# A change to a kernel

A Trainium2 kernel in raw Bass. Each change is traced through the code before it is run; then its result is given, and at the end why.

## The inputs

From the reference program:

~~~python
kernel_name = 'mk_adaln_attn_ffn_d2_seqx_r8_71c9fd'
~~~

The reference program's inputs, by name, type and shape:

~~~text
x: float32 [64, 32, 512]
itok_B_78_3631: int32 [64]
itok_B_0_4: int32 [64]
itok_B_6_15: int32 [64]
itok_B_0_7: int32 [64]
L0_cond_log_dt: float32 [32]
L0_cond_C: float32 [32, 64, 2]
L0_cond_log_A_real: float32 [32, 64]
L0_cond_A_imag: float32 [32, 64]
L0_cond_D: float32 [32]
L0_attn_wq: float32 [512, 6144]
L0_attn_wkv: float32 [512, 8256]
L0_attn_wo: float32 [4096, 512]
L0_cond2_weight: float32 [512, 512]
L0_cond2_bias: float32 [512]
L0_cond2_lora_A: float32 [5, 512, 32]
L0_cond2_lora_B: float32 [512, 32]
L0_ffn_w_gate: float32 [8, 170, 64]
L0_ffn_w_up: float32 [8, 170, 64]
L0_ffn_w_down: float32 [8, 64, 170]
L1_cond_base_weight: float32 [512, 512]
L1_cond_base_bias: float32 [512]
L1_cond_lora_A_w: float32 [32, 16, 512]
L1_cond_lora_B_w: float32 [32, 512, 16]
L1_attn_bv_q: float32 [4, 128]
L1_attn_bv_k: float32 [4, 128]
L1_attn_bv_v: float32 [4, 128]
L1_cond2_W: float32 [512, 512]
L1_cond2_Wr: float32 [8, 512]
L1_cond2_A: float32 [8, 16, 512]
L1_cond2_B: float32 [8, 512, 16]
L1_ffn_W_base: float32 [512, 512]
L1_ffn_b_base: float32 [512]
L1_ffn_W_router: float32 [8, 512]
L1_ffn_b_router: float32 [8]
L1_ffn_lora_A: float32 [8, 512, 16]
L1_ffn_lora_B: float32 [8, 16, 512]
~~~

## The kernel

This version passes the check below. Parts that the changes do not touch are left out, as marked.

~~~python
from contextlib import ExitStack
import numpy as np
import concourse.bass as bass
from concourse import mybir
F32 = mybir.dt.float32
F32R = mybir.dt.float32r
I32 = mybir.dt.int32
U32 = mybir.dt.uint32
ACT = mybir.ActivationFunctionType
ALU = mybir.AluOpType
AX_X = mybir.AxisListType.X
P = 128
BATCH, SEQ, DIM = 64, 32, 512
TOK = BATCH * SEQ
KC = DIM // P
TT = 512
NT = TOK // TT
SUBS = TT // P
BPT = TT // SEQ
HEADS, DH, DQ = 32, 128, 192
GH = 2
# ... lines 22 to 26 left out
LI, LJ = 16, 32
# ... lines 28 to 30 left out
HT = -(-HID // P)
# ... lines 32 to 35 left out
LAB, LR = 5, 32
ADA, AR = 32, 16
ABATCH = P // AR
# ... lines 39 to 45 stand in the diff
NEG = -1e30
MAGIC = 12582912.0
# ... lines 48 to 61 left out
def constant_table():
# ... lines 63 to 76 left out
    fields = {
# ... lines 78 to 83 left out
        "ident": np.eye(P),
        "ones": np.ones((P, P)),
        "labeler": np.stack([p // LR, np.full(P, P // LR)], 1),
        "own_batch": (p // AR)[:, None] == np.arange(BPT)[None] % ABATCH,
# ... lines 88 to 93 stand in the diff
    at, n = {}, 0
    for name, a in fields.items():
# ... lines 96 to 109 stand in the diff
    ctx = ExitStack()
    with ctx:
        def sb(stack, name, shape, dt=F32):
            return stack.enter_context(nc.sbuf_tensor(name, shape, dt))
        def sem(stack, name):
            return stack.enter_context(nc.semaphore(name))
        def overlaid(stack, name, shape):
            with nc.sbuf_tensor(f"{name}_f32", shape, F32) as plain:
                pass
            return plain, sb(stack, name, shape, F32R)
        resid = sb(ctx, "resid", [P, KC, TOK])
# ... lines 121 to 126 stand in the diff
        def mm3(pe, out, w, x, start, stop):
            pe.matmul(out, w[0], x[0], start=start, stop=False)
            pe.matmul(out, w[0], x[1], start=False, stop=False)
            return pe.matmul(out, w[1], x[0], start=False, stop=stop)
        later = {
# ... lines 132 to 134 left out
            "rows": sb(ctx, "gather_rows", [P, BATCH // ABATCH], U32),
            "lang": sb(ctx, "lang", [P, TOK // P, NE]),
            "rows_now": sb(ctx, "rows_now", [P, AGROUPS], U32),
# ... lines 138 to 144 stand in the diff
        s4d_and_convolution(nc, t, sb, sem, const, consts, resid, psum, kernel_rows, later, hw, v_tok)
        attention(nc, t, sb, sem, overlaid, const, mm3, resid, psum, kept_raw, kept, hw, v_tok)
        attn.close()
        later["ranks_raw"], later["ranks"] = overlaid(ctx, "ranks", [P, 4, TT])
        octonion_ffn(nc, t, sb, sem, overlaid, const, mm3, resid, psum, kept_raw, kept, later)
        layer_one(nc, t, sb, sem, const, mm3, resid, psum, kept_raw, kept, later)
def wait_apart(engine, semaphore, value, passed):
    engine.wait_ge(semaphore, value)
    engine.sem_inc(passed, 1)
def chained(engine, semaphore):
    n = [0]
    def then(ins):
        n[0] += 1
        ins.then_inc(semaphore, 1)
        engine.wait_ge(semaphore, n[0])
    def tt(out, a, b, op):
        then(engine.tensor_tensor(out, a, b, op))
# ... lines 162 to 164 left out
        then(engine.scalar_tensor_tensor(out=out, in0=a, scalar=s, in1=b, op0=op0, op1=op1))
# ... lines 166 to 181 left out
def s4d_and_convolution(nc, t, sb, sem, const, consts, resid, psum, kernel_rows, later, hw, v_tok):
    ctx = ExitStack()
    with ctx:
        NW = 2 * LI + LJ
        HALF = SEQ // 2
        NB = 4
        PB, NCB = TT // (KC * BATCH), 4
# ... lines 189 to 200 left out
        left = sb(ctx, "left", [P, SEQ, LI])
        right = sb(ctx, "right", [P, SEQ, LJ])
        skip = sb(ctx, "skip", [LI, SEQ * LJ])
        rows = sb(ctx, "rows", [LI, SEQ * LJ])
# ... lines 205 to 219 left out
        overlapping = bass.AP(tensor=kernel_rows.tensor, offset=0, ap=[[RROW, SEQ], [1, P], [1, DIM]])
        base = theta[:].rearrange("p h n -> p (h n)")[:, 0:3 * OCT * OH * OD // P].rearrange("p (w n) -> p w n", w=3)
        ids_i = sb(ctx, "ids_i", [P, ID_COLS], I32)
        ids = sb(ctx, "ids", [P, ID_COLS])
# ... lines 224 to 234 stand in the diff
            for c in range(KC):
                sp.dma_start(resid[:, c, :], t["xT"][c * P:(c + 1) * P, :]).then_inc(x_in, 16)
# ... lines 237 to 242 left out
            def store_rows(half):
                sp.wait_ge(rows_ready, half + 1)
# ... lines 245 to 254 left out
                    load_hankel(it * NB + b, b)
            store_rows(0)
# ... lines 257 to 262 stand in the diff
            sp.dma_start(base, t["oct_base"]).then_inc(later_in, 16)
            store_rows(1)
            load_four(HALF // NB - 1)
# ... lines 266 to 271 stand in the diff
            def per_lag(a, n):
                return a.unsqueeze(2).broadcast_to([P, a.shape[1], n])
            def per_position(a, n=HALF):
                return a.unsqueeze(1).broadcast_to([P, n, a.shape[1]])
# ... lines 276 to 312 left out
            def factors(half):
                part = slice(half * HALF, (half + 1) * HALF)
                dve.wait_ge(trig_done, half + 2)
# ... lines 316 to 319 left out
                tt(tn, theta[:, part, LI:2 * LI], per_lag(cti[:, part], LI), ALU.mult)
                tt(lf, lf, tn, ALU.add)
                tt(lf, lf, mag[:, part, 0:LI], ALU.mult)
                dve.sem_inc(factors_ready, 1)
# ... lines 324 to 330 stand in the diff
                    dve.wait_ge(conv_done, it * NCB + (k + 1))
                    at = bass.ds(it * (PB * NCB) + k * PB, PB)
                    y = psum[:, k, :].rearrange("p (s c b) -> p s c b", s=PB, c=KC)
                    for half, (dst, sem_done) in enumerate(((y0[:, :, :, at], y_first),
# ... lines 335 to 363 left out
            then(dve.tensor_copy(later["rows"][:], rows_f))
# ... lines 365 to 379 left out
        def _(act):
# ... lines 381 to 383 left out
            act.activation(mag[:], mag[:], ACT.Exp).then_inc(mag_done, 1)
            def sines(half):
# ... lines 386 to 392 stand in the diff
        def _(pool):
            then, tt, ts, _ = chained(pool, pool_step)
# ... lines 395 to 430 left out
        @block.tensor
        def _(pe):
# ... lines 433 to 439 stand in the diff
                for k in range(NCB):
                    pe.wait_ge(bank_free, it * NCB + (k + 1))
                    for s in range(PB):
                        h = k * PB + s
                        pe.wait_ge(hankel_in[h % NB], it * (16 * PB * NCB // NB) + 16 * (h // NB + 1))
                        for d in range(KC):
# ... lines 446 to 448 left out
                            mm = pe.matmul(psum[:, k, a:a + n * BATCH], hankel[:, h % NB, (KC - 1 - d) * P:(KC - d) * P],
                                           u.rearrange("p c b s -> p c (b s)"), start=(d == 0), stop=(d == KC - 1))
# ... lines 451 to 458 stand in the diff
                convolve(it)
            pe.wait_ge(sums_ready, 1)
            pe.matmul(psum[:, 4, 0:3], const("ones"), ffn[:, 4:7], start=True, stop=True).then_inc(sums_done, 1)
            pe.matmul(psum[:, 4, 4:16], const("ones"), l1[:, 32:44], start=True, stop=True).then_inc(sums_done, 1)
# ... lines 463 to 467 left out
VCOLS = 2 * GH * DH
# ... lines 469 to 480 left out
        self.raw = sb(stack, "raw", [P, 3, KC * 2 * DH])
        self.kept_raw, self.kept = kept_raw, kept
        self.raw_in = [sem(stack, f"raw_in{i}") for i in range(3)]
# ... lines 484 to 495 left out
    def part(self, kind, j, low, plain=False):
# ... lines 497 to 503 left out
    def high(self, act, it, kind, js, fresh=False):
# ... lines 505 to 516 left out
    def sums(self, pool, it, kind, ks, fresh=False):
# ... lines 518 to 547 left out
    def first_low(self, pool, it, kind, fresh=False):
# ... lines 549 to 551 left out
    def last_low(self, pool, it, kind, fresh=False):
# ... lines 553 to 556 left out
        kind = f"H{k}"
        (p, _), = self.landed(0, kind)
        before = {"H0": it * 35, "H1": it * 35 + 7, "H2": it * 35 + 28, "H3": it * 35 + 35}[kind]
# ... lines 560 to 564 left out
        for half, p in ((0, 2), (1, 0)):
# ... lines 566 to 570 left out
    ctx = ExitStack()
# ... lines 572 to 830 left out
                def then(ins):
                    n[0] += 1
                    ins.then_inc(soft_step, 1)
                    dve.wait_ge(soft_step, sm * NSOFT + n[0])
# ... lines 835 to 1149 left out
    now, raw = later["rows_now"], later["ranks_raw"]
    pool.tensor_copy(now[:], later["rows"][:, bass.ds(tile * AGROUPS, AGROUPS)]).then_inc(later["rows_copied"], 1)
# ... lines 1152 to 1157 left out
def octonion_ffn(nc, t, sb, sem, overlaid, const, mm3, resid, psum, kept_raw, kept, later):
    ctx = ExitStack()
    with ctx:
# ... lines 1161 to 1164 left out
        small, label_mask = later["ffn"], later["label_mask"]
        x_hi, x_lo = (sb(ctx, n, [P, KC, TT], F32R) for n in ("x_hi", "x_lo"))
# ... lines 1167 to 1169 left out
        rank, fifth, rank_lo, rank_hi = ranks_raw[:, 0, :], ranks_raw[0:2 * LR, 1, :], ranks[:, 0, :], ranks[:, 2, :]
# ... lines 1171 to 1178 left out
        x_used, x_hi_done, x_ready = sem(ctx, "x_used"), sem(ctx, "x_hi_done"), sem(ctx, "x_ready")
# ... lines 1180 to 1185 left out
        raw_in = sem(ctx, "l1_raw_in")
        passed = sem(ctx, "ffn_passed")
        A_OFF, B_OFF = KC * DIM, KC * DIM + KC * LAB * LR
        LINKS = 2 * len(TERN)
        RUNS = [TERN[k][1] // (OH if k < 2 else OD) for k in range(len(TERN))]
        def c2(off, n=P):
# ... lines 1192 to 1199 left out
        def cols(a, c, tile):
            return a[:, c, bass.ds(tile * TT, TT)]
        s_gate, s_up, s_down = small[:, 10:11], small[:, 11:12], small[:, 12:13]
        with nc.Block() as block:
            @block.sync
            def _(sp):
# ... lines 1206 to 1211 left out
                with sp.Fori(1, NT) as tile:
                    for k in range(len(TERN)):
                        sp.wait_ge(tern_ready, tile * len(TERN) + (k + 1 - len(TERN)))
# ... lines 1215 to 1223 stand in the diff
                    wait_apart(act, x_used, tile * KC + (c + 1), passed)
                    act.activation(x_hi[:, c, :], cols(resid, c, tile), ACT.Copy).then_inc(x_hi_done, 1)
                def z_high(tile, c):
                    if c == 0:
                        wait_apart(act, up_done, tile * HT, passed)
                    act.activation(z_hi[:, c, :], cols(zf, c, tile), ACT.Copy).then_inc(z_hi_done, 1)
                def ranks_high(tile):
                    act.wait_ge(masked, tile * 3 + 3)
                    act.activation(rank_hi, rank, ACT.Copy).then_inc(rank_hi_done, 1)
                def save_z(tile):
                    for m in range(KC):
                        wait_apart(act, z_done, tile * KC + (m + 1), passed)
                        act.activation(cols(zf, m, tile), psum[:, 4 + m, :], ACT.Identity,
                                       bias=small[:, m:m + 1]).then_inc(z_saved, 1)
# ... lines 1238 to 1314 left out
                    def mine(k, rows):
                        return label_mask[0:rows, k, bass.ds(tile * BPT, BPT)].unsqueeze(2).broadcast_to([rows, BPT, SEQ])
# ... lines 1317 to 1362 left out
            def _(pe):
# ... lines 1364 to 1388 left out
                with pe.Fori(0, NT) as tile:
# ... lines 1390 to 1402 left out
                    def down_product(h):
# ... lines 1404 to 1408 left out
                        for m in range(KC):
                            if h == 0:
                                pe.wait_ge(down_free, tile * KC + (m + 1))
                            wt = down[0:r, h * DIM + m * P:h * DIM + (m + 1) * P]
                            pe.matmul(psum[:, 4 + m, :], wt, h_hi[0:r, h % 3, :], start=(h == 0), stop=False)
                            mm = pe.matmul(psum[:, 4 + m, :], wt, h_lo[0:r, h % 3, :], start=False, stop=(h == HT - 1))
# ... lines 1415 to 1423 left out
def layer_one(nc, t, sb, sem, const, mm3, resid, psum, kept_raw, kept, later):
    NM = 2
    ctx = ExitStack()
    with ctx:
        w_raw, w_lo = kept_raw, kept
        w_hi = sb(ctx, "w1_hi", [P, L1_COLS], F32R)
        x_hi, x_lo = (sb(ctx, n, [P, KC, TT], F32R) for n in ("x1_hi", "x1_lo"))
# ... lines 1431 to 1442 stand in the diff
        gat = sb(ctx, "gat", [P, 12, SUBS * NE])
        gat_i = sb(ctx, "gat_i", [P, SUBS * NE], U32)
        spread = sb(ctx, "spread", [P, SUBS, NE, ER])
        l1_hi_done, l1_ready, prep_step = sem(ctx, "l1_hi_done"), sem(ctx, "l1_ready"), sem(ctx, "prep_step")
        l1_pool_ready = sem(ctx, "l1_pool_ready")
# ... lines 1448 to 1450 left out
        x_used, x0_ready = sem(ctx, "x1_used"), sem(ctx, "x0_ready")
        x_hi_done, x_ready = sem(ctx, "x1_hi_done"), sem(ctx, "x1_ready")
# ... lines 1453 to 1456 left out
        rows_done, rows_saved = sem(ctx, "rows_done"), sem(ctx, "rows_saved")
        turned, tok_done, s_done, sig_done, att_done = (
# ... lines 1459 to 1476 stand in the diff
                sp.sem_inc(wide_free, 1)
                with sp.Fori(0, NT) as tile:
                    for m in range(KC):
                        sp.wait_ge(out_ready, tile * KC + (KC + m + 1))
                        sp.dma_start(t["out"][m * P:(m + 1) * P, bass.ds(tile * TT, TT)], wide[:, m, :]).then_inc(out_stored, 16)
# ... lines 1482 to 1484 left out
            def _(pool):
                def low_parts(tile):
                    for c in range(KC):
                        pool.wait_ge(x_hi_done, tile * 2 * KC + (c + 1))
                        pool.tensor_tensor(x_lo[:, c, :], mine(tile, c), x_hi[:, c, :].bitcast(F32),
                                           ALU.subtract).then_inc(x0_ready, 1)
                    pool.wait_ge(b_hi_done, tile + 1)
                    pool.tensor_tensor(b_lo[:], b_raw, b_hi[:].bitcast(F32), ALU.subtract).then_inc(b_ready, 1)
# ... lines 1493 to 1498 left out
                for k, (a, b) in enumerate(L1_PIECES[1:]):
                    pool.wait_ge(prep_step, k + 1)
                    pool.tensor_tensor(w_lo[:, a:b], w_raw[:, a:b], w_hi[:, a:b].bitcast(F32),
# ... lines 1502 to 1509 stand in the diff
                    next_gather(tile)
                low_parts(NT - 1)
            @block.scalar
            def _(act):
                def x_high(tile, c):
                    wait_apart(act, x_used, tile * KC + (c + 1), act_passed)
                    act.activation(x_hi[:, c, :], mine(tile, c), ACT.Copy).then_inc(x_hi_done, 1)
                def later_high(k):
                    a, b = L1_PIECES[k]
                    act.activation(w_hi[:, a:b], w_raw[:, a:b], ACT.Copy).then_inc(prep_step, 1)
                def work(tile, first=False):
                    act.activation(probe[:], const("count")[:, 0:1], ACT.Sigmoid).then_inc(table_kept, 1)
# ... lines 1522 to 1534 left out
                    for m in range(KC):
# ... lines 1536 to 1538 left out
                        act.activation(wide[:, m, :], psum[:, 4 + m, :], ACT.Identity,
                                       bias=small[:, m:m + 1]).then_inc(wide_done, 1)
                    for m in range(KC):
                        act.wait_ge(turned, tile * KC + (m + 1))
                        act.activation(tok[:, m, :], psum[:, m % 2, :], ACT.Copy).then_inc(tok_done, 1)
                        act.wait_ge(s_done, tile * KC + (m + 1))
                        act.activation(att[:, m, :], psum[:, 2 + m % 2, :], ACT.Sigmoid,
                                       scale=SCALE1).then_inc(sig_done, 1)
# ... lines 1547 to 1566 stand in the diff
                    x_high(0, c)
# ... lines 1568 to 1576 left out
            def _(dve):
                def gate_chain(tile, first):
                    k = [0]
                    def then(*several):
                        for ins in several:
                            k[0] += 1
                            ins.then_inc(gate_step, 1)
                        dve.wait_ge(gate_step, tile * (NG + NS) + (first + k[0]))
                    return then, k
                def g(i, n=NE):
                    return gat[:, i, 0:SUBS * n].rearrange("p (s e) -> p s e", s=SUBS)
                def per(a):
                    return a.unsqueeze(2).broadcast_to([P, SUBS, NE])
                def row(a):
                    return a.unsqueeze(1).broadcast_to([P, SUBS, NE])
                def tt(then, out, a, b, op):
                    then(dve.tensor_tensor(out, a, b, op))
                def top2_gates(tile):
# ... lines 1595 to 1601 stand in the diff
                    then(*[dve.max(top[:, s, :], lg[:, s, :]) for s in range(SUBS)])
                    dve.sem_inc(dve_passed, 1)
                    then(*[dve.max_index(gat_i[:, s * NE:(s + 1) * NE], top[:, s, :], lg[:, s, :]) for s in range(SUBS)])
                    then(dve.tensor_copy(g(6), gat_i[:].rearrange("p (s e) -> p s e", s=SUBS)))
                    e2, w1, w2 = gat[:, 2, 0:SUBS], gat[:, 3, 0:SUBS], gat[:, 3, SUBS:2 * SUBS]
                    tt(then, e2, top[:, :, 1], top[:, :, 0], ALU.subtract)
                    dve.wait_ge(e_done, tile + 1)
                    then(dve.tensor_scalar(w2, e2, 2.0, None, ALU.mult))
                    then(dve.tensor_scalar(w1, e2, -2.0, 2.0, ALU.mult, ALU.add))
                    tt(then, hot, row(const("iota")), per(g(6)[:, :, 0]), ALU.is_equal)
                    tt(then, gates, hot, per(w1), ALU.mult)
                    tt(then, hot, row(const("iota")), per(g(6)[:, :, 1]), ALU.is_equal)
                    tt(then, hot, hot, per(w2), ALU.mult)
# ... lines 1615 to 1626 stand in the diff
                    src = srt
                    for d, dst in ((1, cum), (2, alt), (4, cum)):
# ... lines 1629 to 1643 stand in the diff
                def mask_att(dve, tile, m):
# ... lines 1645 to 1649 left out
                def add_attention(tile, m):
                    dve.wait_ge(pv_done, tile * KC + (m + 1))
                    dve.scalar_tensor_tensor(out=mine(tile, m), in0=psum[:, 4 + m, :], scalar=small[:, 12 + m:13 + m],
                                             in1=mine(tile, m), op0=ALU.mult, op1=ALU.add).then_inc(resid_done, 1)
# ... lines 1654 to 1658 left out
                for c in range(KC):
                    at = slice(c * DIM, (c + 1) * DIM)
                    dve.wait_ge(l1_hi_done, c + 1)
                    dve.tensor_tensor(w_lo[:, at], w_raw[:, at], w_hi[:, at].bitcast(F32), ALU.subtract).then_inc(l1_ready, 1)
                def adapter_ranks(tile):
# ... lines 1664 to 1673 left out
                    dve.tensor_tensor(r_lo[:], rank, r_hi[:].bitcast(F32), ALU.subtract).then_inc(r_ready, 1)
                with dve.Fori(0, NT) as tile:
# ... lines 1676 to 1684 left out
                    for m in range(1, KC):
# ... lines 1686 to 1714 stand in the diff
                    return x_hi[:, c, :], x_lo[:, c, :]
                pe.sem_inc(x_used, KC)
                with pe.Fori(0, NT) as tile:
                    def base(c):
                        pe.wait_ge(x0_ready, tile * KC + (c + 1))
                        pe.wait_ge(l1_ready, c + 1)
                        for m in range(KC):
                            if c == 0:
                                pe.wait_ge(out_ready, tile * KC + (m + 1))
                            mm3(pe, psum[:, 4 + m, :], wt("Wc", c * DIM + m * P), xs(c), c == 0, False)
                    GT = TT // AGROUPS
                    pe.wait_ge(gathered, tile * GATHERED + GATHERED)
                    for g in range(AGROUPS):
                        for c in range(KC):
                            tr = pe.transpose(psum[:, g, c * P:(c + 1) * P], a_raw[:, g, c * P:(c + 1) * P], const("ident"))
# ... lines 1730 to 1733 left out
                    for g in range(AGROUPS):
                        pe.wait_ge(a_ready, tile * AGROUPS + (g + 1))
                        cols = slice(g * GT, (g + 1) * GT)
                        for c in range(KC):
                            mm = mm3(pe, psum[:, 2, cols], (a_hi[:, g, c * P:(c + 1) * P], a_lo[:, g, c * P:(c + 1) * P]),
# ... lines 1739 to 1744 left out
                    for m in range(KC):
                        for g in range(AGROUPS):
                            cols = slice(g * GT, (g + 1) * GT)
                            mm = mm3(pe, psum[:, 4 + m, cols], (b_hi[:, g, m * P:(m + 1) * P], b_lo[:, g, m * P:(m + 1) * P]),
                                     (r_hi[:, cols], r_lo[:, cols]), False, g == AGROUPS - 1)
                        mm.then_inc(base_done, 1)
                    def turn_and_score(m):
# ... lines 1752 to 1755 left out
                        for i in range(SUBS):
                            tr = pe.transpose(psum[:, m % 2, i * P:(i + 1) * P], wide[:, m, i * P:(i + 1) * P], const("ident"))
                        tr.then_inc(turned, 1)
                        pe.wait_ge(bound_done, tile * KC + (m + 1))
                        for i in range(SUBS):
                            cols = slice(i * P, (i + 1) * P)
                            mm = pe.matmul(psum[:, 2 + m % 2, cols], bound[:, m, cols], wide[:, m, cols], start=True, stop=True)
                        mm.then_inc(s_done, 1)
                    def attend(m):
                        pe.wait_ge(tok_done, tile * KC + (m + 1))
                        pe.wait_ge(att_done, tile * KC + (m + 1))
                        for i in range(SUBS):
                            cols = slice(i * P, (i + 1) * P)
                            mm = pe.matmul(psum[:, 4 + m, cols], tok[:, m, cols], att[:, m, cols], start=True, stop=True)
                        mm.then_inc(pv_done, 1)
                    for m in range(KC):
                        turn_and_score(m)
                        if m >= 2:
# ... lines 1774 to 1818 stand in the diff
    a = {k: np.asarray(v) for k, v in inputs.items()}
    f32 = np.float32
    def chunks(w, width=None):
        return w.reshape(KC, P, -1).transpose(1, 0, 2).reshape(P, -1)
    def flipped(w):
        return w.reshape(KC, P, -1)[:, ::-1].reshape(KC * P, -1)
    def both(w):
        return np.concatenate([w.T, w.T], 0)
    arrays = {}
# ... lines 1828 to 1832 left out
    skip = np.zeros((LI, SEQ, LJ), f32)
# ... lines 1834 to 1852 left out
    j_of, _ = octonion_table()
# ... lines 1854 to 1858 left out
    dn = dn.reshape(NT, HTP // NT, P, DIM).transpose(0, 2, 1, 3).reshape(NT, P, -1)
    arrays["oct_w"] = np.concatenate(gate_up + [dn], 2)
    arrays["ada_a"] = a["L1_cond_lora_A_w"].reshape(ADA * AR, DIM)
# ... lines 1862 to 1875 stand in the diff
    small[:, 20:24], small[:, 24:28], small[:, 28:32] = (a[f"L1_attn_bv_{n}"].T for n in "qkv")
    arrays["l1_small"] = small
    arrays["router_bias"] = np.broadcast_to(a["L1_ffn_b_router"], (P, NE))
# ... lines 1879 to 1892 left out
~~~

## The check

Each version is built for the chip and then run in the instruction-level simulator with its race detector on. The run must end, and the outputs must be finite and agree with the reference within bounds. A version can fail by a data race, a semaphore race, a deadlock, NaN or inf, wrong values, a read of memory that it has not written, or a refusal by the build. The simulator fills memory that was never written with NaN and refuses most reads of bytes that still belong to an earlier tile. The race detector takes semaphore waits and drains, with what follows from them, as order. Queue order serves between TensorE's matmuls and transposes, except in the row-tile case below; on another engine it does not order a compute instruction's write after an earlier compute instruction's read, whatever the distance. It also counts as data races, when nothing orders them, two engines on one PSUM bank and 32-partition quadrant, reads included; two matmuls from different row tiles of one tiling mode into one bank and quadrant; and two Pool instructions in which different Q7 cores both read or both write the same 16 partitions, the cores being counted from each operand's start partition. A wait on an engine's compute instruction covers its earlier compute instructions. Most reads of SBUF or PSUM bytes last written under another tensor's name are refused, padding included.

## Change 1, to the kernel above

~~~diff
--- before.py
+++ after.py
@@ -39,7 +39,7 @@
 AGROUPS = BPT // ABATCH
 GATHERED = 16 * 2 * AGROUPS
 NE, ER = 8, 16
-LOGITS_AT, GATES_AT = 3, 11
+LOGITS_AT, GATES_AT, RANKS_AT = 2, 8, 12
 ID_COLS = BATCH + BATCH // ABATCH + TOK // P
 SCALE0 = float(DQ) ** -0.5
 SCALE1 = float(P) ** -0.5 * 4.0
@@ -88,6 +88,7 @@
         "adapter_rank": (p % AR)[:, None],
         "iota": np.broadcast_to(np.arange(NE), (P, NE)),
         "count": np.broadcast_to(1 + np.arange(NE), (P, NE)),
+        "per_count": np.broadcast_to(1.0 / (1 + np.arange(NE)), (P, NE)),
         "sign_up": sign_up.reshape(P, -1),
         "sign_down": sign_down.reshape(P, -1),
     }
@@ -96,14 +97,17 @@
         at[name] = (n, n + a.shape[1])
         n += a.shape[1]
     return np.concatenate(list(fields.values()), 1).astype(np.float32), at
-L1_BLOCKS = [("Wc", KC * DIM), ("W2", KC * DIM), ("Wf", KC * DIM), ("A2", KC * P), ("B2", DIM),
-             ("Af", KC * P), ("Bf", DIM), ("R2", KC * NE), ("Rf", KC * NE)]
+CW = DIM + P + NE
+CL = DIM + P
+CROWS = KC + 1
+L1_BLOCKS = [("Wc", KC * DIM), ("CC", CROWS * CW), ("A2", KC * P), ("Bf", DIM), ("R2", KC * NE)]
 L1_AT, _n = {}, 0
 for _name, _w in L1_BLOCKS:
     L1_AT[_name] = _n
     _n += _w
 L1_COLS = _n
-L1_PIECES = [(a, min(a + KC * DIM, L1_COLS)) for a in range(0, L1_COLS, KC * DIM)]
+KEPT_COLS = 8256
+L1_PIECES = [(0, KC * DIM), (KC * DIM, 2 * KC * DIM), (2 * KC * DIM, L1_COLS)]
 C2_COLS = KC * DIM + KC * LAB * LR + DIM
 def build_program(nc, t):
     _, CONST = constant_table()
@@ -121,6 +125,7 @@
         consts = sb(ctx, "consts", [P, t["consts"].shape[1]])
         psum = ctx.enter_context(nc.psum_tensor("psum", [P, 8, TT], F32))
         kernel_rows = nc.dram_tensor("kernel_rows", [SEQ, RROW], F32, kind="Internal").ap()
+        t["l1_comp"] = nc.dram_tensor("l1_comp", [P, CROWS * CW], F32, kind="Internal").ap()
         def const(name):
             a, b = CONST[name]
             return consts[:, a:b]
@@ -138,7 +143,7 @@
             "rows_copied": sem(ctx, "rows_copied"), "gathered": sem(ctx, "gathered"),
             "passed": sem(ctx, "gather_passed"),
         }
-        kept_raw, kept = overlaid(ctx, "kept", [P, L1_COLS])
+        kept_raw, kept = overlaid(ctx, "kept", [P, KEPT_COLS])
         attn = ctx.enter_context(ExitStack())
         hw = HeadWeights(attn, sb, sem, overlaid, kept_raw, kept)
         v_tok = sb(attn, "v_tok", [P, 2, 2, SUBS, GH * DH])
@@ -224,11 +229,26 @@
         ffn, l1 = later["ffn"], later["l1"]
         later_in = sem(ctx, "later_in")
         sums_ready, sums_done = sem(ctx, "sums_ready"), sem(ctx, "sums_done")
+        comp_in = [sem(ctx, f"comp_in{c}") for c in range(KC)]
+        comp_done, comp_copied, comp_stored = sem(ctx, "comp_done"), sem(ctx, "comp_copied"), sem(ctx, "comp_stored")
+        kept_f = hw.kept_raw
+        def comp_part(c, off, n):
+            at = c * (CW + CL) + off
+            return kept_f[:, at:at + n]
+        def comp_stage(i):
+            at = KC * (CW + CL) + i * CW if i < KC else 0
+            return kept_f[:, at:at + CW]
+        def comp_banks(i):
+            wide_bank = (0, 1, 2, 6, 7)[i]
+            bank, at = (3, i * (CW - DIM)) if i < 3 else (5, (i - 3) * (CW - DIM))
+            return psum[:, wide_bank, :], psum[:, bank, at:at + CW - DIM]
         block = ctx.enter_context(nc.Block())
         @block.sync
         def _(sp):
             sp.dma_start(prm[:], t["s4d"]).then_inc(prm_in, 16)
             sp.dma_start(consts[:], t["consts"]).then_inc(const_in, 16)
+            for c in range(KC):
+                sp.dma_start(comp_part(c, 0, CW + CL), t["comp_w"][c]).then_inc(comp_in[c], 16)
             sp.dma_start(skip[:], t["skip"]).then_inc(params_in, 16)
             sp.dma_start(lensi[:], t["lengths"]).then_inc(params_in, 16)
             sp.dma_start(kernel_rows[:, DIM:RROW], t["zeros"]).then_inc(rows_stored, 16)
@@ -257,6 +277,9 @@
             sp.wait_ge(rows_stored, 32)
             for b in range(NB):
                 load_hankel(b, b)
+            for i in range(CROWS):
+                sp.wait_ge(comp_copied, 2 * (i + 1))
+                sp.dma_start(t["l1_comp"][:, i * CW:(i + 1) * CW], comp_stage(i)).then_inc(comp_stored, 16)
             with sp.Fori(1, HALF // NB - 1) as it:
                 load_four(it)
             sp.wait_ge(factors_ready, 2)
@@ -266,6 +289,7 @@
             sp.wait_ge(rows_stored, 48)
             with sp.Fori(HALF // NB, SEQ // NB) as it:
                 load_four(it)
+            sp.wait_ge(comp_stored, 16 * CROWS)
         @block.vector
         def _(dve):
             then, tt, ts, stt = chained(dve, step)
@@ -324,7 +348,7 @@
             def kernels(half):
                 dve.wait_ge(kernels_done, half + 1)
                 cols = slice(half * HALF * LJ, (half + 1) * HALF * LJ)
-                tt(rows[:, cols], psum[0:LI, 5 + half, :], skip[:, cols], ALU.add)
+                tt(rows[:, cols], psum[0:LI, 4 + half, :], skip[:, cols], ALU.add)
                 dve.sem_inc(rows_ready, 1)
             def mask_turn(it):
                 for k in range(NCB):
@@ -386,7 +410,14 @@
                 part = slice(half * HALF, (half + 1) * HALF)
                 act.wait_ge(trig_ready, half + 1)
                 act.activation(theta[:, part, :], theta[:, part, :], ACT.Sin).then_inc(trig_done, 1)
+            def composite_out(i):
+                act.wait_ge(comp_done, i + 1)
+                wide_part, narrow_part = comp_banks(i)
+                act.activation(comp_stage(i)[:, 0:DIM], wide_part, ACT.Copy).then_inc(comp_copied, 1)
+                act.activation(comp_stage(i)[:, DIM:], narrow_part, ACT.Copy).then_inc(comp_copied, 1)
             sines(0)
+            for i in range(CROWS):
+                composite_out(i)
             sines(1)
             hw.high(act, 0, "H0", range(7), fresh=True)
         @block.gpsimd
@@ -433,7 +464,7 @@
             def kernels(half):
                 pe.wait_ge(factors_ready, half + 1)
                 for h in range(HALF):
-                    mm = pe.matmul(psum[0:LI, 5 + half, h * LJ:(h + 1) * LJ], left[:, half * HALF + h, :],
+                    mm = pe.matmul(psum[0:LI, 4 + half, h * LJ:(h + 1) * LJ], left[:, half * HALF + h, :],
                                    right[:, half * HALF + h, :], start=True, stop=True)
                 mm.then_inc(kernels_done, 1)
             def convolve(it):
@@ -451,8 +482,20 @@
                         if s < PB - 1:
                             mm.then_inc(hankel_free, 1)
                     mm.then_inc(conv_done, 1)
+            def composite(i):
+                for c in range(KC):
+                    if i == 0:
+                        pe.wait_ge(comp_in[c], 16)
+                    left_cols = comp_part(c, CW + i * P, P)
+                    wide_part, narrow_part = comp_banks(i)
+                    pe.matmul(wide_part, left_cols, comp_part(c, 0, DIM), start=(c == 0), stop=(c == KC - 1))
+                    mm = pe.matmul(narrow_part, left_cols, comp_part(c, DIM, CW - DIM), start=(c == 0), stop=(c == KC - 1))
+                mm.then_inc(comp_done, 1)
+            for i in range(CROWS):
+                composite(i)
             kernels(0)
             pe.wait_ge(x_in, 16 * KC)
+            pe.wait_ge(comp_copied, 2 * CROWS)
             convolve(0)
             kernels(1)
             with pe.Fori(1, SEQ // (PB * NCB) - 1) as it:
@@ -1215,9 +1258,11 @@
                         load(tile, k)
                 sp.wait_ge(z_done, NT * KC)
                 raw = kept_raw
-                for a, b in L1_PIECES:
-                    sp.dma_start(raw[:, a:b], t["l1_w"][:, a:b]).then_inc(raw_in, 16)
-                sp.wait_ge(raw_in, 16 * len(L1_PIECES))
+                first, after = L1_AT["CC"], L1_AT["A2"]
+                sp.dma_start(raw[:, 0:first], t["l1_w"][:, 0:first]).then_inc(raw_in, 16)
+                sp.dma_start(raw[:, first:after], t["l1_comp"]).then_inc(raw_in, 16)
+                sp.dma_start(raw[:, after:L1_COLS], t["l1_w"][:, first:]).then_inc(raw_in, 16)
+                sp.wait_ge(raw_in, 16 * 3)
             @block.scalar
             def _(act):
                 def x_high(tile, c):
@@ -1431,12 +1476,13 @@
         r_hi, r_lo = (sb(ctx, n, [P, TT], F32R) for n in ("r_hi", "r_lo"))
         wide = sb(ctx, "wide", [P, KC, TT])
         misc = sb(ctx, "misc", [P, 2, TT])
-        rank, gate_T = misc[:, 0, :], misc[:, 1, :]
+        rank, h_kept = misc[:, 0, :], misc[:, 1, :]
         bound, tok, att = (sb(ctx, n, [P, KC, TT]) for n in ("bound", "tok", "att"))
-        logit_rows = sb(ctx, "logit_rows", [2 * NE, TT])
+        logit_rows = sb(ctx, "logit_rows", [NM * 2 * NE, TT])
         probe = sb(ctx, "probe", [P, 1])
         table_kept = sem(ctx, "table_kept")
-        routers = sb(ctx, "routers", [P, NM, KC, 2, NE], F32R)
+        routers = sb(ctx, "routers", [P, KC, NM, 2, NE], F32R)
+        rank_router = sb(ctx, "rank_router", [P, 2, NE], F32R)
         a_raw, b_raw = later["ranks_raw"][:, 0:AGROUPS, :], later["ranks_raw"][:, AGROUPS:, :]
         a_hi, a_lo, b_hi, b_lo = (sb(ctx, n, [P, AGROUPS, DIM], F32R) for n in ("a_hi", "a_lo", "b_hi", "b_lo"))
         small, lang = later["l1"], later["lang"]
@@ -1459,18 +1505,21 @@
             sem(ctx, n) for n in ("turned", "tok_done", "s_done", "sig_done", "att_done"))
         pv_done, resid_done = sem(ctx, "pv1_done"), sem(ctx, "resid_done")
         logits_done, gate_step, e_done = sem(ctx, "logits_done"), sem(ctx, "gate_step"), sem(ctx, "e_done")
-        spread_done, gateT_done, gateT_copied = sem(ctx, "spread_done"), sem(ctx, "gateT_done"), sem(ctx, "gateT_copied")
+        spread_done, gateT_done, h_copied = sem(ctx, "spread_done"), sem(ctx, "gateT_done"), sem(ctx, "h_copied")
         h_done, gated, g_hi_done, g_ready = (sem(ctx, n) for n in ("h_done", "gated", "g_hi_done", "g_ready"))
-        moe_done, c_hi_done, c_ready = sem(ctx, "moe_done"), sem(ctx, "c_hi_done"), sem(ctx, "c_ready")
+        moe_done = sem(ctx, "moe_done")
         out_ready, out_stored = sem(ctx, "out_ready"), sem(ctx, "out_stored")
         act_passed, dve_passed = sem(ctx, "act_passed"), sem(ctx, "dve_passed")
         pe_passed = sem(ctx, "pe_passed")
         def wt(block, off, n=P):
             a = L1_AT[block] + off
             return w_hi[:, a:a + n], w_lo[:, a:a + n]
+        def cc(row, off, n=P):
+            return wt("CC", row * CW + off, n)
         def mine(tile, m):
             return resid[:, m, bass.ds(tile * TT, TT)]
-        NG, NS = 19, 21
+        NG, NS = 19, 17
+        RB_AT = SUBS * NM * 2 * NE
         with nc.Block() as block:
             @block.sync
             def _(sp):
@@ -1502,8 +1551,12 @@
                                        ALU.subtract).then_inc(l1_pool_ready, 1)
                 pool.wait_ge(l1_pool_ready, len(L1_PIECES) - 1)
                 for i, w in enumerate((w_hi, w_lo)):
-                    pool.tensor_copy(routers[:, :, :, i, :], w[:, L1_AT["R2"]:].bitcast(F32)
-                                     .rearrange("p (l c e) -> p l c e", l=NM, c=KC)).then_inc(l1_pool_ready, 1)
+                    at = L1_AT["CC"]
+                    both = w[:, at:at + CROWS * CW].bitcast(F32).rearrange("p (c n) -> p c n", c=CROWS)[:, :, CL:]
+                    pool.tensor_copy(routers[:, :, 0, i, :], w[:, L1_AT["R2"]:L1_COLS].bitcast(F32)
+                                     .rearrange("p (c e) -> p c e", c=KC)).then_inc(l1_pool_ready, 1)
+                    pool.tensor_copy(routers[:, :, 1, i, :], both[:, 0:KC, :]).then_inc(l1_pool_ready, 1)
+                    pool.tensor_copy(rank_router[:, i, :], both[:, KC, :]).then_inc(l1_pool_ready, 1)
                 next_gather(0)
                 with pool.Fori(1, NT - 1) as tile:
                     low_parts(tile)
@@ -1547,20 +1600,16 @@
                     for m in range(KC):
                         wait_apart(act, resid_done, tile * KC + (m + 1), act_passed)
                         act.activation(x_hi[:, m, :], mine(tile, m), ACT.Copy).then_inc(x_hi_done, 1)
+                    act.wait_ge(rows_done, tile + 1)
+                    act.activation(logit_rows[:], psum[0:NM * 2 * NE, 3, :], ACT.Copy).then_inc(rows_saved, 1)
                     for layer in range(NM):
-                        act.wait_ge(rows_done, tile * NM + (layer + 1))
-                        act.activation(logit_rows[:], psum[0:2 * NE, 3, :], ACT.Copy).then_inc(rows_saved, 1)
+                        act.wait_ge(h_done, tile * NM + (layer + 1))
+                        act.activation(h_kept, psum[:, 1 + 2 * layer, :], ACT.Copy).then_inc(h_copied, 1)
                         if layer == 0:
                             act.wait_ge(gate_step, tile * (NG + NS) + 12)
                             act.activation(gat[:, 2, 0:SUBS], gat[:, 2, 0:SUBS], ACT.Sigmoid).then_inc(e_done, 1)
-                        act.wait_ge(gateT_done, tile * NM + (layer + 1))
-                        act.activation(gate_T, psum[:, 2, :], ACT.Copy).then_inc(gateT_copied, 1)
                         act.wait_ge(gated, tile * NM + (layer + 1))
                         act.activation(r_hi[:], rank, ACT.Copy).then_inc(g_hi_done, 1)
-                        if layer == 0:
-                            for m in range(KC):
-                                act.wait_ge(moe_done, tile * KC * NM + (m + 1))
-                                act.activation(x_hi[:, m, :], psum[:, 4 + m, :], ACT.Copy).then_inc(c_hi_done, 1)
                 for c in range(KC):
                     at = slice(c * DIM, (c + 1) * DIM)
                     act.activation(w_hi[:, at], w_raw[:, at], ACT.Copy).then_inc(l1_hi_done, 1)
@@ -1595,7 +1644,7 @@
                     then, k = gate_chain(tile, 0)
                     dve.wait_ge(logits_done, tile * NM + 1)
                     lg, top, hot, gates = g(0), g(1), g(4), g(5)
-                    both = psum[:, 0, 0:SUBS * 2 * NE].rearrange("p (s a e) -> p s a e", s=SUBS, a=2)
+                    both = psum[:, 0, 0:RB_AT].rearrange("p (s a e) -> p s a e", s=SUBS, a=NM * 2)
                     tt(then, lg, both[:, :, 1, :], lang[:, bass.ds(tile * SUBS, SUBS), :], ALU.add)
                     tt(then, lg, both[:, :, 0, :], lg, ALU.add)
                     dve.sem_inc(dve_passed, 1)
@@ -1615,12 +1664,15 @@
                     tt(then, gates, gates, hot, ALU.add)
                     assert k[0] == NG, k
                     return gates
-                def sparsemax_gates(tile):
-                    then, k = gate_chain(tile, NG)
+                def early_logits(then):
+                    both = psum[:, 0, 0:RB_AT].rearrange("p (s a e) -> p s a e", s=SUBS, a=NM * 2)
+                    tt(then, g(0), both[:, :, 3, :], row(small[:, 56:64]), ALU.add)
+                    tt(then, g(0), both[:, :, 2, :], g(0), ALU.add)
+                def sparsemax_gates(tile, then, k):
                     dve.wait_ge(logits_done, tile * NM + 2)
-                    z, srt, cum, alt, sup = g(0), g(1), g(4), g(5), g(6)
-                    both = psum[:, 0, SUBS * 2 * NE:2 * SUBS * 2 * NE].rearrange("p (s a e) -> p s a e", s=SUBS, a=2)
-                    tt(then, z, both[:, :, 1, :], row(small[:, 56:64]), ALU.add)
+                    z, srt, cum, alt = g(0), g(1), g(4), g(5)
+                    both = psum[:, 0, RB_AT:RB_AT + SUBS * 2 * NE].rearrange("p (s a e) -> p s a e", s=SUBS, a=2)
+                    tt(then, z, both[:, :, 1, :], z, ALU.add)
                     tt(then, z, both[:, :, 0, :], z, ALU.add)
                     dve.sem_inc(dve_passed, 1)
                     then(*[dve.max(srt[:, s, :], z[:, s, :]) for s in range(SUBS)])
@@ -1629,15 +1681,10 @@
                         then(dve.tensor_copy(dst[:, :, 0:d], src[:, :, 0:d]))
                         tt(then, dst[:, :, d:], src[:, :, d:], src[:, :, 0:NE - d], ALU.add)
                         src = dst
-                    tt(then, alt, srt, row(const("count")), ALU.mult)
-                    then(dve.scalar_tensor_tensor(out=sup, in0=alt, scalar=1.0, in1=cum, op0=ALU.add, op1=ALU.is_gt))
-                    kz, ts_, tau = gat[:, 2, 0:SUBS], gat[:, 2, SUBS:2 * SUBS], gat[:, 3, 0:SUBS]
-                    then(dve.tensor_reduce(kz, sup, AX_X, ALU.add))
-                    tt(then, alt, row(const("count")), per(kz), ALU.is_equal)
-                    tt(then, alt, alt, cum, ALU.mult)
-                    then(dve.tensor_reduce(ts_, alt, AX_X, ALU.add))
-                    then(dve.reciprocal(kz, kz))
-                    then(dve.scalar_tensor_tensor(out=tau, in0=ts_, scalar=-1.0, in1=kz, op0=ALU.add, op1=ALU.mult))
+                    tau = gat[:, 3, 0:SUBS]
+                    then(dve.scalar_tensor_tensor(out=alt, in0=cum, scalar=-1.0, in1=row(const("per_count")),
+                                                  op0=ALU.add, op1=ALU.mult))
+                    then(dve.tensor_reduce(tau, alt, AX_X, ALU.max))
                     tt(then, z, z, per(tau), ALU.subtract)
                     assert k[0] == NS, k
                     return z
@@ -1686,29 +1733,26 @@
                         add_attention(tile, m)
                         x_low(tile, m - 1)
                     x_low(tile, KC - 1)
-                    for layer, gates_of in enumerate((top2_gates, sparsemax_gates)):
-                        gates = gates_of(tile)
+                    for layer in range(NM):
+                        gates = top2_gates(tile) if layer == 0 else sparsemax_gates(tile, then, k)
                         wide_gates = gates.unsqueeze(3).broadcast_to([P, SUBS, NE, ER])
                         if layer == 0:
                             dve.tensor_copy(spread[:], wide_gates).then_inc(spread_done, 1)
+                            then, k = gate_chain(tile, NG)
+                            early_logits(then)
                         else:
                             dve.tensor_scalar(spread[:], wide_gates, 0.0, None, ALU.max).then_inc(spread_done, 1)
-                        dve.wait_ge(h_done, tile * NM + (layer + 1))
-                        dve.wait_ge(gateT_copied, tile * NM + (layer + 1))
-                        dve.tensor_tensor(rank, psum[:, 1, :], gate_T, ALU.mult).then_inc(gated, 1)
+                        dve.wait_ge(h_copied, tile * NM + (layer + 1))
+                        dve.wait_ge(gateT_done, tile * NM + (layer + 1))
+                        dve.tensor_tensor(rank, psum[:, 2, :], h_kept, ALU.mult).then_inc(gated, 1)
                         dve.wait_ge(g_hi_done, tile * NM + (layer + 1))
                         dve.tensor_tensor(r_lo[:], rank, r_hi[:].bitcast(F32),
                                           ALU.subtract).then_inc(g_ready, 1)
-                        for m in range(KC):
-                            if layer == 0:
-                                dve.wait_ge(c_hi_done, tile * KC + (m + 1))
-                                dve.tensor_tensor(x_lo[:, m, :], psum[:, 4 + m, :], x_hi[:, m, :].bitcast(F32),
-                                                  ALU.subtract).then_inc(c_ready, 1)
-                            else:
-                                dve.wait_ge(moe_done, tile * KC * NM + (KC + m + 1))
-                                dve.scalar_tensor_tensor(out=wide[:, m, :], in0=psum[:, 4 + m, :],
-                                                         scalar=small[:, 4 + m:5 + m], in1=mine(tile, m),
-                                                         op0=ALU.add, op1=ALU.add).then_inc(out_ready, 1)
+                    for m in range(KC):
+                        dve.wait_ge(moe_done, tile * KC + (m + 1))
+                        dve.scalar_tensor_tensor(out=wide[:, m, :], in0=psum[:, 4 + m, :],
+                                                 scalar=small[:, 4 + m:5 + m], in1=mine(tile, m),
+                                                 op0=ALU.add, op1=ALU.add).then_inc(out_ready, 1)
             @block.tensor
             def _(pe):
                 def xs(c):
@@ -1774,45 +1818,54 @@
                             attend(m - 2)
                     attend(KC - 2)
                     attend(KC - 1)
-                    for layer, (W, A, B) in enumerate((("W2", "A2", "B2"), ("Wf", "Af", "Bf"))):
-                        def expert_ranks_and_logits(c):
-                            if layer == 0:
-                                pe.wait_ge(x_ready, tile * KC + (c + 1))
-                            else:
-                                pe.wait_ge(c_ready, tile * KC + (c + 1))
-                            mm = mm3(pe, psum[:, 1, :], wt(A, c * P), xs(c), c == 0, c == KC - 1)
-                            if c == KC - 1:
-                                mm.then_inc(h_done, 1)
-                            for i in range(2):
-                                mm = pe.matmul(psum[0:2 * NE, 3, :], routers[:, layer, c, :, :].rearrange("p a e -> p (a e)"), xs(c)[i],
-                                               start=(c == 0 and i == 0), stop=(c == KC - 1 and i == 1))
-                            if c == KC - 1:
-                                mm.then_inc(rows_done, 1)
-                        def base_products(first, last):
-                            for c, m in [(n // KC, n % KC) for n in range(first, last)]:
-                                mm = mm3(pe, psum[:, 4 + m, :], wt(W, c * DIM + m * P), xs(c), c == 0, False)
-                                if layer == 1 and m == KC - 1:
-                                    mm.then_inc(x_used, 1)
-                        pe.wait_ge(l1_pool_ready, len(L1_PIECES) + 1)
-                        for c in range(KC):
-                            expert_ranks_and_logits(c)
-                        base_products(0, LOGITS_AT)
-                        wait_apart(pe, rows_saved, tile * NM + (layer + 1), pe_passed)
-                        for i in range(SUBS):
-                            at = (layer * SUBS + i) * 2 * NE
-                            tr = pe.transpose(psum[:, 0, at:at + 2 * NE], logit_rows[:, i * P:(i + 1) * P],
-                                              const("ident")[0:2 * NE, 0:2 * NE])
-                        tr.then_inc(logits_done, 1)
-                        base_products(LOGITS_AT, GATES_AT)
+                    def base_products(first, last):
+                        for c, m in [(n // KC, n % KC) for n in range(first, last)]:
+                            mm = mm3(pe, psum[:, 4 + m, :], cc(c, m * P), xs(c), c == 0, False)
+                            if m == KC - 1:
+                                mm.then_inc(x_used, 1)
+                    def turn_gates(layer):
                         pe.wait_ge(spread_done, tile * NM + (layer + 1))
                         for i in range(SUBS):
                             tr = pe.transpose(psum[:, 2, i * P:(i + 1) * P], spread[:, i, :, :].rearrange("p e r -> p (e r)"),
                                               const("ident"))
                         tr.then_inc(gateT_done, 1)
-                        base_products(GATES_AT, KC * KC)
-                        pe.wait_ge(g_ready, tile * NM + (layer + 1))
-                        for m in range(KC):
-                            mm3(pe, psum[:, 4 + m, :], wt(B, m * P), (r_hi[:], r_lo[:]), False, True).then_inc(moe_done, 1)
+                    pe.wait_ge(l1_pool_ready, len(L1_PIECES) + 5)
+                    for c in range(KC):
+                        pe.wait_ge(x_ready, tile * KC + (c + 1))
+                        for i in range(2):
+                            mm = pe.matmul(psum[0:NM * 2 * NE, 3, :], routers[:, c, :, :, :].rearrange("p l a e -> p (l a e)"),
+                                           xs(c)[i], start=(c == 0 and i == 0), stop=(c == KC - 1 and i == 1))
+                        if c == KC - 1:
+                            mm.then_inc(rows_done, 1)
+                        mm = mm3(pe, psum[:, 1, :], wt("A2", c * P), xs(c), c == 0, c == KC - 1)
+                    mm.then_inc(h_done, 1)
+                    base_products(0, LOGITS_AT)
+                    wait_apart(pe, rows_saved, tile + 1, pe_passed)
+                    for i in range(SUBS):
+                        at = i * NM * 2 * NE
+                        tr = pe.transpose(psum[:, 0, at:at + NM * 2 * NE], logit_rows[:, i * P:(i + 1) * P],
+                                          const("ident")[0:NM * 2 * NE, 0:NM * 2 * NE])
+                    tr.then_inc(logits_done, 1)
+                    for c in range(KC):
+                        mm3(pe, psum[:, 3, :], cc(c, DIM), xs(c), c == 0, False)
+                    base_products(LOGITS_AT, GATES_AT)
+                    turn_gates(0)
+                    base_products(GATES_AT, RANKS_AT)
+                    pe.wait_ge(g_ready, tile * NM + 1)
+                    for i in range(SUBS):
+                        at = RB_AT + i * 2 * NE
+                        for j, r in enumerate((r_hi, r_lo)):
+                            mm = pe.matmul(psum[:, 0, at:at + 2 * NE], r[:, i * P:(i + 1) * P],
+                                           rank_router[:].rearrange("p a e -> p (a e)"), start=(j == 0), stop=(j == 1))
+                    mm.then_inc(logits_done, 1)
+                    mm3(pe, psum[:, 3, :], cc(KC, DIM), (r_hi[:], r_lo[:]), False, True).then_inc(h_done, 1)
+                    for m in range(KC):
+                        mm3(pe, psum[:, 4 + m, :], cc(KC, m * P), (r_hi[:], r_lo[:]), False, False)
+                    turn_gates(1)
+                    base_products(RANKS_AT, KC * KC)
+                    pe.wait_ge(g_ready, tile * NM + 2)
+                    for m in range(KC):
+                        mm3(pe, psum[:, 4 + m, :], wt("Bf", m * P), (r_hi[:], r_lo[:]), False, True).then_inc(moe_done, 1)
 def kernel(**inputs):
     import concourse.bacc as bacc
     from concourse.bass_utils import run_bass_kernel_spmd
@@ -1862,14 +1915,14 @@
     arrays["ada_b"] = a["L1_cond_lora_B_w"].transpose(0, 2, 1).reshape(ADA * AR, DIM)
     blocks = {
         "Wc": chunks(a["L1_cond_base_weight"].T),
-        "W2": chunks(a["L1_cond2_W"].T), "Wf": chunks(a["L1_ffn_W_base"].T),
         "A2": chunks(a["L1_cond2_A"].reshape(NE * ER, DIM).T),
-        "B2": a["L1_cond2_B"].transpose(0, 2, 1).reshape(NE * ER, DIM),
-        "Af": chunks(a["L1_ffn_lora_A"].transpose(1, 0, 2).reshape(DIM, NE * ER)),
         "Bf": a["L1_ffn_lora_B"].reshape(NE * ER, DIM),
-        "R2": chunks(a["L1_cond2_Wr"].T), "Rf": chunks(a["L1_ffn_W_router"].T),
+        "R2": chunks(a["L1_cond2_Wr"].T),
     }
-    arrays["l1_w"] = np.concatenate([blocks[n] for n, _ in L1_BLOCKS], 1)
+    arrays["l1_w"] = np.concatenate([blocks[n] for n, _ in L1_BLOCKS if n != "CC"], 1)
+    arrays["comp_w"] = np.concatenate([
+        a["L1_ffn_W_base"].T, a["L1_ffn_lora_A"].transpose(1, 0, 2).reshape(DIM, NE * ER), a["L1_ffn_W_router"].T,
+        a["L1_cond2_W"], a["L1_cond2_B"].transpose(1, 0, 2).reshape(DIM, NE * ER)], 1).reshape(KC, P, CW + CL)
     small = np.zeros((P, 32), f32)
     small[:, 0:4] = a["L1_cond_base_bias"].reshape(KC, P).T
     small[:, 4:8] = a["L1_ffn_b_base"].reshape(KC, P).T
~~~

### Trace

1. Hunks in order.
 - Constants: `LOGITS_AT, GATES_AT, RANKS_AT = 2, 8, 12`; a `per_count` field.
 - Weight layout: blocks Wc, CC, A2, Bf, R2; `KEPT_COLS = 8256`; three `L1_PIECES`.
 - DRAM scratch `l1_comp`; `kept` sized by `KEPT_COLS`.
 - First stage: semaphores `comp_in`, `comp_done`, `comp_copied`, `comp_stored`; views of `kept_raw`; PSUM banks 0, 1, 2, 6, 7 (wide) and 3, 5 (narrow).
 - Sync: composite loads and stores. Vector and TensorE: `kernels` moves from banks 5, 6 to 4, 5. Scalar: `composite_out`. TensorE: `composite`.
 - FFN stage: three loads of `raw`.
 - Layer one: `h_kept`, wider `logit_rows`, `routers`, `rank_router`, merged router rows, shorter sparsemax, one final output pass.
 - Host: `comp_w`, shorter `l1_w`.

2. Widths. CW = 512+128+8 = 648, CL = 640, CROWS = 5. CC takes 3240 columns. L1_COLS = 2048+3240+512+512+32 = 6344. The old sum was 3·2048 + 4·512 + 64 = 8256, so `KEPT_COLS` keeps the old size. Composite inputs take 4·1288 = 5152 columns; stages 0 to 3 run from 5152 to 7744; stage 4 sits at 0. All fit in 8256. `l1_w` has 3104 columns, and `t["l1_w"][:, first:]` is 1056 wide, matching 5288 to 6344. Closed.

3. Composite on TensorE. For each i, `composite(i)` runs over c = 0..3, writing `wide_part` and `narrow_part`. The only wait inside is `if i == 0: pe.wait_ge(comp_in[c], 16)`. The calls are back to back: `for i in range(CROWS): composite(i)`. The wait `pe.wait_ge(comp_copied, 2 * CROWS)` stands only before `convolve(0)`.
 By `comp_banks`:
 - i=0: wide bank 0, narrow bank 3 columns 0 to 136.
 - i=1: wide bank 1, narrow bank 3 columns 136 to 272.
 - i=2: wide bank 2, narrow bank 3 columns 272 to 408.
 - i=3: wide bank 6, narrow bank 5 columns 0 to 136.
 - i=4: wide bank 7, narrow bank 5 columns 136 to 272.

4. Accumulation inside a shared bank. Does the start of i=1 in bank 3 damage i=0? The Trainium skill's PSUM page says the first matmul of a group clears written-bits over the bank, not data. Group 0 has stopped before group 1 starts, since TensorE matmuls keep program order, and no later matmul adds to columns 0 to 136. The data stay right. Closed.

5. The Scalar side. `composite_out(0)` does `act.wait_ge(comp_done, 1)`, copies bank 0, then runs `act.activation(comp_stage(i)[:, DIM:], narrow_part, ACT.Copy)`, which reads bank 3, columns 0 to 136, on all 128 partitions. Is TensorE kept off bank 3 meanwhile?
 `comp_done` reaches 1 at the last matmul of composite(0). TensorE then goes straight to composite(1), whose four narrow matmuls write bank 3, columns 136 to 272, all four quadrants. composite(2) writes bank 3 again.
 An order would need either TensorE to wait for `comp_copied >= 2` before composite(1), or Scalar to wait for `comp_done >= 3` before its first read of bank 3. Neither is there.
 `sines(0)` precedes `composite_out(0)` on Scalar and waits for `trig_ready`, raised from the Vector sine chain; that wait gives no order after composite(1) or composite(2), which Vector has not awaited in any printed line. `comp_done >= 1` covers composite(0) and what precedes it only.
 So the Scalar read of bank 3 and the TensorE writes of bank 3 are unordered. Disjoint columns do not help: the Trainium skill's PSUM page says a collision goes by bank and quadrant, and the check counts it as a data race.
 The same holds at i=1 against composite(2) in bank 3, and at i=3 against composite(4) in bank 5. This fault stands on every run, because no wait path exists.

6. Later users of those banks. `kernels(0)` writes bank 4, which no composite uses. `convolve(0)` (banks 0 to 3) and `kernels(1)` (bank 5) follow `comp_copied >= 10`. Those are ordered.

7. Can the added waits block for ever? Sync issues the composite loads near the start, TensorE waits on them, Scalar on TensorE, and the stores on Scalar; Sync has issued the first kernel-row loads before it waits on `comp_copied`. No return edge from the stores to TensorE's composite is printed. Closed for the printed lines.

8. Stages in `kept_raw`. Stage 4 overwrites composite input columns 0 to 648, after `comp_done >= 5`, so after all reads. `hw.high(act, 0, "H0", range(7), fresh=True)` follows on Scalar with no wait on `comp_stored`; whether it writes those columns of `kept`, and whether Pool does so earlier, depends on left-out lines, so nothing is concluded. `sp.wait_ge(comp_stored, 16 * CROWS)` orders the DRAM reads of `l1_comp` in the FFN stage after the stores.

9. Layer one, counts. Pool raises `l1_pool_ready` to 2 and then by 6 copies, so 8; TensorE waits for 3+5 = 8. The sparsemax chain has 2 early, 2 late, 4 max, 6 scan, 2 threshold and 1 subtract steps: 17 = NS. The sigmoid wait of 12 meets 2+4+4+1+1. `x_used` gains 4 per tile from `m == KC - 1`, as `x_high` expects. `moe_done` gains 4 per tile, from the layer-2 loop only.

10. Layer one, banks. Bank 3 takes `cc(c, DIM)` after `rows_saved`, so after Scalar's read. Bank 0 at RB_AT = 128 is written after `g_ready` at tile·2+1, which follows `early_logits` and its chained waits on Vector. Bank 2 is rewritten by `turn_gates(1)` after the same `g_ready`. `h_kept` is rewritten after `h_done` 2, which follows `g_ready` 1 and so the first product. `r_hi` is rewritten after `gated` 2, which follows `gateT_done` 2 and all earlier TensorE reads. These close.

11. Algebra. W_f·W_2 with its low-rank row set is accumulated through `comp_w`, and max over k of (cum_k − 1)/k on sorted values is the sparsemax threshold. No value fault is seen.

12. Weighing. The bank 3 and bank 5 conflict lies in the first block, is visible in printed lines, and is met before layer one. The unseen `hw` writes would at most add another race, later on Scalar's queue. The forecast is a data race by PSUM bank sharing between Scalar's narrow copy and the next composite's matmuls.

Verdict before the run: it fails with a data race (chance of passing: 6 in 100).

### Result

The version failed with a data race.

~~~text
PsumBankConflict: PSUM bank conflict (core 0): Activation READ(psum) and the earlier PE WRITE(psum) both use PSUM bank 3, partitions 0-31, and nothing orders them: the earlier instruction is PE instruction #24 and engine Activation is only synchronized with PE instructions through #8.
Prior Instruction I-686 :  PE Matmult out=[dt.float32@psum_set+1808:[[4096, 128], [1, 136]]] in=[dt.float32@kept_f32_set+4376:[[8256, 128], [1, 136]], dt.float32@kept_f32_set+4768:[[8256, 128], [1, 128]]] start_tensor_calc=False stop_tensor_calc=True tile_size=(128, 128) tile_position=(0, 0)  update:S[comp_done]++1
Current Instruction I-505 : ACT Activation out=[dt.float32@kept_f32_set+5664:[[8256, 128], [1, 136]]] in=[dt.float32@psum_set+1536:[[4096, 128], [1, 136]], 0, 1, 0] func=ActivationFunctionType.Copy  update:S[comp_copied]++1
~~~

## Trying a fix

Step 5 of the trace found this fault. PE instruction #24, writing 136 columns at psum offset 1808 (1536 + 2·136), is the last narrow matmul of `composite(2)`; the Activation read at 1536 is the narrow copy of `composite_out(0)`, ordered only through PE #8, the end of `composite(0)`.

~~~diff
--- before.py
+++ after.py
@@ -412,5 +412,5 @@
                 act.activation(theta[:, part, :], theta[:, part, :], ACT.Sin).then_inc(trig_done, 1)
             def composite_out(i):
-                act.wait_ge(comp_done, i + 1)
+                act.wait_ge(comp_done, 3 if i < 3 else CROWS)
                 wide_part, narrow_part = comp_banks(i)
                 act.activation(comp_stage(i)[:, 0:DIM], wide_part, ACT.Copy).then_inc(comp_copied, 1)
~~~

Scalar now reads bank 3 only after composites 0 to 2, and bank 5 only after 3 and 4. TensorE waits for no copy between composites, so no cycle arises, and all counts and columns stay. TensorE returns to these banks only after `comp_copied` reaches 10. The remaining risk is a hidden race: `hw.high` and left-out Pool lines may write `kept` while the stages are still being stored, as step 8 left open. Chance of passing: 70 in 100.

The patched version passed the check.

The run confirms that Scalar's later waits clear the reported bank 3 conflict, and no second fault showed, though the patched version was not run on a chip. The patch cures the fault. It also holds back the wide copies of composites 0 and 3, which the fault did not require: each has a bank of its own, and the later wait could stand between the wide and the narrow copy. The waits of composites 2 and 4 keep their values. The other place to mend is TensorE: a wait on `comp_copied` before it writes a shared bank again. The forecast's `hw.high` and Pool risk was a guess at left-out lines.

## Why change 1 failed

The deciding rule, in the check's text and the Trainium skill's PSUM page, is that two engines on one bank and quadrant must be ordered, whatever columns they touch. Before the change this block had no composite groups, and its printed PSUM users, TensorE and Vector, were kept apart by waits on `kernels_done`, `conv_done` and `bank_free`, though the lines that raise `bank_free` are left out. A chip overlapping the two would be harmed: the page gives an error status and wrong read data.

The trace in hindsight. Step 5 decided it. The recount holds: 6344 and 8256 columns, stage ends 7744, 17 gate steps, 8 Pool increments, RB_AT 128.

Step 5's account of what raises `trig_ready` rests on left-out lines. Step 8 left open `hw.high` and Pool writes over the stages in `kept_raw`; the patched version, with that `hw.high` call and the stores unchanged, drew no report, which settles it for the simulator only. The result also leaves the bank 5 pair unreported, but by the printed lines the narrow copy of composite 3 was unordered with `composite(4)` in the same way, and the patch orders that pair too.

To carry over. When a change packs several matmul groups into one PSUM bank and another engine drains them one by one, check that each drain is ordered against every group written to that bank in the same quadrants, since disjoint columns do not separate two engines. Either the drain waits for the last of those groups, or the next group waits for the drain. If copies are then reordered, recheck every counted wait on them.
